# A change to a kernel

A Trainium2 kernel in raw Bass. Each change is traced through the code before it is run; then its result is given, and at the end why.

## The inputs

The reference program's inputs, by name, type and shape:

~~~text
L0_attn_x: float32 [1, 4096, 256]
L0_attn_w_qkv: float32 [768, 256]
L0_attn_w_conv1: float32 [256]
L0_ffn_centroids: float32 [8, 256]
L0_ffn_ln_g: float32 [8, 256]
L0_ffn_ln_b: float32 [8, 256]
L0_ffn_w1: float32 [8, 1024, 256]
L0_ffn_b1: float32 [8, 1024]
L0_ffn_w2: float32 [8, 256, 1024]
L0_ffn_b2: float32 [8, 256]
L1_attn_Wq: float32 [256, 256]
L1_attn_bq: float32 [256]
L1_attn_Wk: float32 [256, 256]
L1_attn_bk: float32 [256]
L1_attn_Wv: float32 [256, 256]
L1_attn_bv: float32 [256]
L1_attn_Wo: float32 [256, 256]
L1_attn_bo: float32 [256]
L1_ffn_gamma: float32 [256]
L1_ffn_wq: float32 [2048, 256]
L1_ffn_keys: float32 [8, 64, 2, 128]
L1_ffn_table_down: float32 [16384, 256]
L1_ffn_table_up: float32 [16384, 256]
~~~

## The kernel

This version passes the check below. Parts that the changes do not touch are left out, as marked.

~~~python
import numpy as np
import concourse.bass as bass
from concourse import mybir
from contextlib import ExitStack
F32, F16, BF16 = mybir.dt.float32, mybir.dt.float16, mybir.dt.bfloat16
U32, I32 = mybir.dt.uint32, mybir.dt.int32
ALU = mybir.AluOpType
ACT = mybir.ActivationFunctionType
AXX = mybir.AxisListType.X
P = 128
N = 4096
C = 256
NT = N // P
CC = C // P
EPS = 1e-5
E = 8
# ... lines 17 to 22 left out
FACTOR, KEPT = 2 * C, 2 * C + 4
BLANK, L0_GROUPS = 4, 4
BLANKS = -(-ET // BLANK)
class Chain:
# ... lines 27 to 39 left out
    def leave(self, steps):
        assert self.n == self.per_step, (self.n, self.per_step)
# ... lines 42 to 52 left out
def l0_prepare(nc, mem, d, m):
# ... lines 54 to 56 left out
    raw, xn, second = m.rows[:, :, C:2 * C], m.xn, m.rows[:, :, 0:C]
# ... lines 58 to 60 left out
    sd2, r2 = m.rows[:, :, SCALE], m.r2
# ... lines 62 to 76 left out
    with nc.Block() as block:
# ... lines 78 to 90 left out
        def _(pool):
# ... lines 92 to 104 left out
            nc.gpsimd.iota(m.rows[:, :, NUMBER].bitcast(I32), [[P, NT]], base=0, channel_multiplier=1
# ... lines 106 to 110 left out
        def _(pe):
            mm = nc.tensor.matmul
            def turn(g):
                pe.wait_ge(xn_made, g + 1)
                for h in range(HALVES):
                    for c in range(CC):
                        if g:
                            pe.wait_ge(*copied(g - 1, h, c))
                        for j in range(4):
                            last = nc.tensor.transpose(bank[CC * h + c][:, j * P:(j + 1) * P],
                                                       m.xn[:, g * T + 4 * h + j, c * P:(c + 1) * P], m.ident[:, :])
                        last.then_inc(m.turned, 1)
# ... lines 123 to 132 left out
            turn(0)
# ... lines 134 to 139 left out
            for g in range(G):
                if g + 1 < G:
                    turn(g + 1)
# ... lines 143 to 205 left out
def l0_route(nc, mem, d, m):
# ... lines 207 to 212 left out
    scan, first = t.sb("scan", [P, E, NT + 1]), t.sb("first_place", [P, E, NT + 1])
# ... lines 214 to 235 left out
    with nc.Block() as block:
        @block.vector
        def _(vec):
# ... lines 239 to 257 left out
            nc.vector.tensor_tensor(m.rows[:, :, TOKEN], m.tok[:, :], t_n[:, :], ALU.mult)
            ch.wait()
            ch.link(nc.vector.tensor_tensor(m.rows[:, :, PULL], m.sig[:, :], m.r2[:, :], ALU.mult))
# ... lines 261 to 271 left out
            ch.link(nc.vector.tensor_tensor(first[:, :, :], scan[:, :, :], tot[:, :, :], ALU.subtract))
            ch.link(nc.vector.tensor_tensor(rank[:, :, :], rank[:, :, :],
                                            first[:, :, 0:NT].rearrange("p e t -> p t e"), ALU.add))
# ... lines 275 to 327 left out
        def _(pe):
            mm = nc.tensor.matmul
            def token_sum(weight, lo=0, hi=NT):
                for i in range(lo, hi):
                    last = mm(ps_c[0:1, 0:C], weight(i), m.xn[:, i, :], start=(i == 0), stop=(i == NT - 1))
                if hi == NT:
# ... lines 334 to 387 left out
        def _(pool):
            pool.wait_ge(placed, 1)
            pool.wait_ge(m.blanked, 16 * BLANKS)
            for i in range(NT):
                nc.gpsimd.indirect_dma_start(
                    out=d["sorted_x"], out_offset=bass.IndirectOffsetOnAxis(ap=m.place[:, i:i + 1], axis=0),
                    in_=m.rows[:, i, :], in_offset=None).then_inc(scattered, 16)
            pool.wait_ge(scattered, 16 * NT)
    t.ctx.close()
def l0_experts(nc, mem, d, m):
    t = Memory(nc, mem.sems)
    B, R, S = 4, 6, 6
# ... lines 400 to 407 left out
    rows = [t.sb(f"x1_rows{b}", [P, KEPT]) for b in range(S)]
    number = t.sb("token_number", [P, S], I32)
    stats, mv = t.sb("stats1", [P, S, 6]), t.sb("mv1", [P, S, 2])
    sd, r1, half, v2, sd2 = (t.sb(f"x1_{n}", [P, S]) for n in ("sd", "r1", "half", "v2", "sd2"))
# ... lines 412 to 430 left out
    one = lambda a, j: a[:, j % S:j % S + 1]
    with nc.Block() as block:
# ... lines 433 to 452 left out
        def _(pe):
            mm = nc.tensor.matmul
            def turn(j):
                pe.wait_ge(xs_in[j % 3], 16 * (j // 3 + 1))
                if j >= 2:
                    pe.wait_ge(shifted, j - 1)
                for c in range(CC):
                    last = nc.tensor.transpose(ps_t[j % 2][:, c * P:(c + 1) * P], xs[j % R][:, c * P:(c + 1) * P],
                                               m.ident[:, :])
                last.then_inc(turned, 1)
            def first(j):
# ... lines 464 to 482 left out
            turn(0)
            first(0)
            turn(1)
            for j in range(ET):
                if j + 1 < ET:
                    first(j + 1)
                if j + 2 < ET:
                    turn(j + 2)
                second(j)
        @block.vector
        def _(vec):
# ... lines 494 to 525 left out
            def residual(j):
                out = rows[j % S]
                vec.wait_ge(gated, j + 1)
                if j >= S:
                    vec.wait_ge(*landed(j - S))
                nc.vector.tensor_copy(number[:, j % S:j % S + 1], xs[j % R][:, NUMBER:NUMBER + 1].bitcast(I32)
# ... lines 532 to 536 left out
                ch.link(nc.vector.bn_stats(stats[:, j % S, :], out[:, 0:C]))
                nc.vector.bn_aggr(mv[:, j % S, :], stats[:, j % S, :]).then_inc(var_given, 1)
            def normalise(j):
                out = rows[j % S]
                vec.wait_ge(sd_given, j + 1)
                ch.link(nc.vector.reciprocal(one(r1, j), one(sd, j)))
                ch.link(nc.vector.tensor_tensor(one(half, j), mv[:, j % S, 1:2], one(r1, j), ALU.mult))
                nc.vector.tensor_tensor(one(v2, j), one(half, j), one(r1, j), ALU.mult).then_inc(v2_given, 1)
                nc.vector.tensor_scalar(out[:, C:2 * C], out[:, 0:C], mv[:, j % S, 0:1], one(r1, j),
                                        ALU.subtract, ALU.mult).then_inc(xn_made, 1)
            def unit(j):
                vec.wait_ge(sd2_given, j + 1)
                ch.link(nc.vector.tensor_scalar(one(sd2, j), one(sd2, j), 1e-12, float(C) ** -0.5, ALU.max, ALU.mult))
                nc.vector.reciprocal(rows[j % S][:, FACTOR:FACTOR + 1], one(sd2, j)).then_inc(r2_given, 1)
            for b in range(S):
                ch.start(nc.vector.memset(rows[b][:, FACTOR:KEPT], 0.0))
# ... lines 553 to 555 left out
            shift(0)
            relu(0)
            shift(1)
            for j in range(ET + 3):
                if j + 1 < ET:
                    relu(j + 1)
                if j + 2 < ET:
                    choose(j + 2)
                    shift(j + 2)
                if 1 <= j <= ET:
                    residual(j - 1)
                if 2 <= j <= ET + 1:
                    normalise(j - 2)
                if 3 <= j:
                    unit(j - 3)
                if j < ET:
                    gate_input(j)
        @block.scalar
        def _(act):
            def relu(j):
                act.wait_ge(chosen, j + 1)
                act.wait_ge(up_a, j + 1)
                for f in range(4, FC):
                    last = nc.scalar.activation(h[j % 2][:, f, :], ps_h[j % 2][:, 1, (f - 4) * P:(f - 3) * P],
                                                ACT.Relu, bias=tab[j % B][:, 2 * CC + f:2 * CC + f + 1])
                last.then_inc(relu_a, 1)
            def gate(j):
                act.wait_ge(given, j + 1)
                nc.scalar.activation(y[j % 3][:, :], y[j % 3][:, :], ACT.Silu, scale=scalar(j, SCALE)).then_inc(gated, 1)
            def deviation(j):
                act.wait_ge(var_given, j + 1)
                nc.scalar.activation(one(sd, j), mv[:, j % S, 1:2], ACT.Sqrt, bias=m.eps[:, :]).then_inc(sd_given, 1)
            def norm(j):
                act.wait_ge(v2_given, j + 1)
                nc.scalar.activation(one(sd2, j), one(v2, j), ACT.Sqrt, scale=float(C)).then_inc(sd2_given, 1)
            relu(0)
            for j in range(ET + 3):
                if 1 <= j <= ET:
                    gate(j - 1)
                if j + 1 < ET:
                    relu(j + 1)
                if 2 <= j <= ET + 1:
                    deviation(j - 2)
                if 3 <= j:
                    norm(j - 3)
        @block.gpsimd
        def _(pool):
            for j in range(ET):
                pool.wait_ge(numbered, j + 1)
                pool.wait_ge(made, j + 1)
                pool.wait_ge(xn_made, j + 1)
                pool.wait_ge(r2_given, j + 1)
                if j >= 2:
                    pool.wait_ge(*landed(j - 2))
                nc.gpsimd.indirect_dma_start(
                    out=d["rows1"], out_offset=bass.IndirectOffsetOnAxis(
                        ap=number[:, j % S:j % S + 1], axis=0),
                    in_=rows[j % S][:, :], in_offset=None
                ).then_inc(stored[j % 2], 16)
            for j in (ET - 2, ET - 1):
                pool.wait_ge(*landed(j))
    t.ctx.close()
H = 16
HD = C // H
PAIRS = H // 2
QB = 512
NQ = N // QB
QT = QB // P
GK = 2
ROWS = 64
SPEC = 32
NSPEC = 6
LO = SPEC + NSPEC
MASKED = -1e30
MSCALE = 256.0
GROUPS = sum(GK * (q + 1) for q in range(NQ))
# ... lines 632 to 637 stand in the diff
    def __init__(self, mem, name, per, credit=0):
        self.sem, self.per, self.credit = mem.sem(name), per, credit
    def at(self, i, k):
        return i * self.per + (self.credit + k)
def load_head(sp, d, m, p, u, hd):
    heads = d["kq16"].rearrange("w s (h e) n -> w s h e n", e=HD)
    ka, qa = m.ka[u], m.qa[u]
    r0 = hd * ROWS
    h = bass.ds(2 * p + hd, 1)
    for which, dst, order in ((0, ka, (0, 1, 0)), (1, qa, (0, 0, 1))):
        for half, r in zip(order, (0, HD, LO)):
            sp.dma_start(dst[r0 + r:r0 + r + HD, :], heads[which, half, h, :, :]
                         ).then_inc(m.pair_loaded[u].sem, 16)
    sp.dma_start(ka[r0 + SPEC:r0 + LO, :], d["kspec"][h, :, :]).then_inc(m.pair_loaded[u].sem, 16)
    sp.dma_start(qa[r0 + SPEC:r0 + LO, :], d["qspec"]).then_inc(m.pair_loaded[u].sem, 16)
def load_pair(sp, d, m, p, u):
    for hd in range(2):
        load_head(sp, d, m, p, u, hd)
def l1_project(nc, mem, d, m):
    t = Memory(nc, mem.sems)
    wv, bv = t.sb("wv", [P, CC, C]), t.sb("bv", [P, C])
    wkq, bkq = t.sb("wkq", [P, 2, CC, C]), t.sb("bkq", [P, 2, CC])
    x32 = [t.sb(f"x32_{b}", [P, QB]) for b in range(2)]
    BATCH = NQ // 2
    halves = [t.sb(f"halves{b}", [P, 2, BATCH * QB], F16) for b in range(2)]
    ps = [t.ps(f"ps_v{b}", [P, 2, C]) for b in range(4)]
    ps_kq = [t.ps(f"ps_kq{b}", [P, QB]) for b in range(4)]
    TG = NT // 4
    kept_rows = d["rows1"][0:N, :].rearrange("(t p) c -> p t c", p=P)
    rows_in = lambda g: (m.rows_in[g], 16 * (2 if g < L0_GROUPS else 1))
    turned = lambda g, c, kind: (m.turned, CC * (TG * (1 + kind) + g) + c + 1)
    copied = lambda g, c, kind: (m.copied[c], TG * (1 + kind) + g + 1)
    wv_in, wkq_in, attn_in = mem.sem("wv_in"), mem.sem("wkq_in"), mem.sem("attention_constants_in")
    summed, added = mem.sem("v_summed"), mem.sem("v_added")
    factors_in, united = mem.sem("x1_factors_in"), mem.sem("xg_rows_made")
    scaled, projected, biased = mem.sem("query_bias_scaled"), mem.sem("kq_projected"), mem.sem("kq_biased")
    high, split = mem.sem("kq_high_given"), mem.sem("kq_split")
    kept = [mem.sem(f"kq_kept{b}") for b in range(2)]
    steps = [(w, c, q) for c in range(CC) for w in range(2) for q in range(NQ)]
    unit_at = [3 * g + 2 for g in range(TG)]
    with nc.Block() as block:
        @block.sync
        def _(sp):
            for g in range(TG):
                sp.dma_start(m.held[:, 4 * g:4 * g + 4, :], kept_rows[:, 4 * g:4 * g + 4, C:2 * C]).then_inc(m.rows_in[g], 16)
            for dst, src in m.attn_loads:
                sp.dma_start(dst, src).then_inc(attn_in, 16)
            sp.dma_start(m.factor[:, :, :], kept_rows[:, :, FACTOR:KEPT]).then_inc(factors_in, 16)
            for n in range(0, len(steps), BATCH):
                w, c, q = steps[n]
                b = n // BATCH % 2
                sp.wait_ge(split, n + BATCH)
                sp.dma_start(d["kq16"][w, :, c * P:(c + 1) * P, q * QB:(q + BATCH) * QB].rearrange("s r n -> r s n"),
                             halves[b][:, :, :]).then_inc(kept[b], 16)
                if n == len(steps) // 2:
                    sp.wait_ge(kept[0], 16 * len(steps) // BATCH // 4)
                    sp.wait_ge(kept[1], 16 * len(steps) // BATCH // 4)
                    load_head(sp, d, m, 0, 0, 0)
                elif n == len(steps) // 2 + BATCH:
                    load_head(sp, d, m, 0, 0, 1)
            sp.wait_ge(attn_in, 16 * len(m.attn_loads))
            for b in range(2):
                sp.wait_ge(kept[b], 16 * len(steps) // BATCH // 2)
        @block.gpsimd
        def _(pool):
            parts = [(m.vall[:, :, :, HD:HD + 1], 1.0), (m.stage[:, :, :], 0.0), (m.from_one[:, :, :], 1.0),
                     (m.from_masked[:, :, :], MASKED), (m.below_one[:, :, :], 1.0), (m.below_masked[:, :, :], MASKED)]
            for u in range(2):
                parts += [(m.vpair[u][:, :, :, HD:], 0.0)]
            for k, (part, value) in enumerate(parts):
                nc.gpsimd.memset(part, value).then_inc(added, 1)
                pool.wait_ge(added, k + 1)
            for hd in range(2):
                r = slice(hd * ROWS, (hd + 1) * ROWS)
                for mask in (m.from_one, m.from_masked):
                    nc.gpsimd.affine_select(out=mask[r, :, :], in_=mask[r, :, :], compare_op=ALU.is_ge, fill=0.0, base=0,
# ... lines 714 to 723 left out
        def _(pe):
            def turn(g):
                pe.wait_ge(*rows_in(g))
                for c in range(CC):
                    if g >= 2:
                        pe.wait_ge(*copied(g - 2, c, 0))
                    for j in range(4):
                        last = nc.tensor.transpose(ps_kq[(CC * g + c) % 4][:, j * P:(j + 1) * P],
                                                   m.held[:, 4 * g + j, c * P:(c + 1) * P], m.ident[:, :])
                    last.then_inc(m.turned, 1)
            def values(g):
                for c in range(CC):
                    pe.wait_ge(*copied(g // 2, c, 0))
                if g >= 4:
                    pe.wait_ge(m.v_free, g - 3)
                for j in range(2):
                    i = 2 * g + j
                    for c in range(CC):
                        last = nc.tensor.matmul(ps[g % 4][:, j, :], m.xnT[:, c, i * P:(i + 1) * P], wv[:, c, :],
                                                start=(c == 0), stop=(c == CC - 1))
                last.then_inc(summed, 1)
# ... lines 745 to 756 left out
            for g in range(2):
                turn(g)
            pe.wait_ge(wv_in, 16 * 2)
            for g in range(TG):
                values(2 * g)
                values(2 * g + 1)
                if g + 2 < TG:
                    turn(g + 2)
# ... lines 765 to 807 left out
                                     scale=(float(HD) ** -0.5 if w else 1.0)).then_inc(biased, 1)
                if n in unit_at:
                    if n == unit_at[0]:
                        act.wait_ge(factors_in, 16)
                    unite(unit_at.index(n))
                if n - 4 in unit_at:
                    take_unit(act, lambda o, i, k: nc.scalar.activation(o, i, ACT.Identity, scale=k),
                              unit_at.index(n - 4), 1)
        @block.vector
        def _(vec):
            def add_bias(g):
                vec.wait_ge(summed, g + 1)
                nc.vector.tensor_tensor(
                    m.vall[:, 2 * g:2 * g + 2, :, 0:HD],
                    ps[g % 4][:, :, :].rearrange("p j (h e) -> p j h e", h=H),
                    bv[:, :].rearrange("p (h e) -> p h e", h=H).unsqueeze(1).broadcast_to([P, 2, H, HD]),
                    ALU.add).then_inc(m.v_free, 1)
            for g in range(2):
                take(vec, nc.vector.tensor_copy, g, 0)
            vec.wait_ge(wv_in, 16 * 2)
            vec.wait_ge(wkq_in, 16 * 4)
            nc.vector.tensor_scalar(bkq[:, 1, :], bkq[:, 1, :], float(HD) ** -0.5, None, ALU.mult).then_inc(scaled, 1)
            for g in range(TG):
                add_bias(2 * g)
                add_bias(2 * g + 1)
                if g + 2 < TG:
                    take(vec, nc.vector.tensor_copy, g + 2, 0)
            for n, (w, c, q) in enumerate(steps):
                b = n // BATCH % 2
                hold = halves[b]
                cols = slice(q % BATCH * QB, (q % BATCH + 1) * QB)
                vec.wait_ge(biased, n + 1)
                if n % BATCH == 0 and n >= 2 * BATCH:
                    vec.wait_ge(kept[b], 16 * (n // BATCH // 2))
                nc.vector.tensor_copy(hold[:, 0, cols], x32[n % 2][:, :]).then_inc(high, 1)
                vec.wait_ge(high, n + 1)
                nc.vector.tensor_tensor(hold[:, 1, cols], x32[n % 2][:, :], hold[:, 0, cols],
                                        ALU.subtract).then_inc(split, 1)
                if n - 4 in unit_at:
                    take_unit(vec, lambda o, i, k: nc.vector.tensor_scalar(o, i, k, None, ALU.mult),
                              unit_at.index(n - 4), 0)
    t.ctx.close()
def l1_attention(nc, mem, d, m):
    t = Memory(nc, mem.sems)
    pT = [t.sb(f"pT{b}", [P, GK, QB]) for b in range(4)]
    o_sb = [t.sb(f"o_sb{b}", [P, QB]) for b in range(2)]
    mxc = [t.sb(f"mxc{b}", [P, 2, QT, NQ]) for b in range(2)]
    mx = t.sb("mx", [P, 2, QT])
    rden = t.sb("rden", [P, QT, 2])
    abias = [t.sb(f"abias_pair{u}", [P, 2, GK * NQ]) for u in range(2)]
    gates = mem.sem("attention_gates")
    st = t.ps("st", [P, 2, GK, QB])
    sq = t.ps("sq", [P, 2, QB])
    o4 = t.ps("o4", [P, QB])
    misc = t.ps("misc", [P, 512])
    turned = misc[:, 0:256].bitcast(F16).rearrange("p (a q) -> p a q", a=QT)
    picked = misc[:, 256:256 + QT * 2 * (HD + 1)].rearrange("p (a h e) -> p a h e", a=QT, h=2)
    c_load = m.pair_loaded
    c_vp = Count(mem, "pair_values_copied", 2)
    c_sq = Count(mem, "scores_for_maxima", CHUNKS)
    c_max = Count(mem, "maxima_taken", CHUNKS, 2)
    c_stage = Count(mem, "maxima_staged", NQ)
    c_turn = Count(mem, "maxima_transposed", NQ)
    c_rows = Count(mem, "maxima_rows_in", NQ)
    c_st = Count(mem, "scores_ready", SLOTS)
    c_exp = Count(mem, "exponentials_ready", SLOTS, 2)
    c_pv = Count(mem, "exponentials_used", GROUPS, GROUPS + 2)
    c_osb = Count(mem, "block_copied", NQ, 1)
    c_pick = Count(mem, "block_picked", NQ, 2)
    c_att = Count(mem, "block_normalised", NQ, 1)
    chain = mem.sem("attention_chain")
    blocks = [[(a, k) for a in range(QT) for k in range(b + 1)] for b in range(NQ)]
    chunks = [(b, hd, a, k) for b in range(NQ) for x in range(0, len(blocks[b]), 2) for hd in (1, 0)
              for a, k in blocks[b][x:x + 2]]
    slots = [(b, g, hd) for b in range(NQ) for g in range(GK * (b + 1)) for hd in range(2)]
    first_slot = {b: slots.index((b, 0, 0)) for b in range(NQ)}
# ... lines 884 to 903 stand in the diff
                return (b - 1) % NQ, b == 0
        return None
    with nc.Block() as block:
        @block.sync
        def _(sp):
            for p in range(1, PAIRS):
                sp.wait_ge(c_pv.sem, c_pv.at(p, -GROUPS))
                load_pair(sp, d, m, p, p % 2)
            for b in range(2):
                sp.wait_ge(m.xg_kept[b], 16 * CC * (NT // 8))
        @block.gpsimd
        def _(pool):
            def prepare(p, u):
                pool.wait_ge(c_pv.sem, c_pv.at(p, -GROUPS))
                pool.sem_inc(gates, 1)
                nc.gpsimd.tensor_copy(m.vpair[u][:, :, :, 0:HD + 1],
                                      m.vall[:, :, bass.ds(2 * p, 2), :]).then_inc(c_vp.sem, 1)
                nc.gpsimd.tensor_copy(abias[u][:, :, :], m.abias[:, bass.ds(2 * p, 2), :]).then_inc(c_vp.sem, 1)
            for p in range(PAIRS):
                prepare(p, p % 2)
        @block.scalar
        def _(act):
            def exponential(p, u, s):
                b, g, hd = slots[s]
                q0 = QB // 2 if g == GK * b + 1 else 0
                if s == 0:
                    act.wait_ge(c_vp.sem, c_vp.at(p, c_vp.per))
                act.wait_ge(c_st.sem, c_st.at(p, s + 1))
                act.wait_ge(c_pv.sem, c_pv.at(p, s // 2 - 1))
                kt = g - GK * b + GK * (NQ - 1)
                nc.scalar.activation(pT[s % 4][:, :, q0:], st[:, s % 2, :, q0:], ACT.Exp,
                                     bias=abias[u][:, hd, kt:kt + 1]).then_inc(c_exp.sem, 1)
            def take_rows(p, u, b):
                act.wait_ge(c_turn.sem, c_turn.at(p, b + 1))
                for hd in range(2):
                    r = hd * ROWS + SPEC
                    last = nc.scalar.copy(
                        m.qa[u][r:r + NSPEC, b * QB:(b + 1) * QB].rearrange("p (a q) -> p a q", a=QT),
                        turned[r:r + NSPEC, :, :])
                last.then_inc(c_rows.sem, 1)
            def copy_block(p, b):
                act.wait_ge(c_pv.sem, c_pv.at(p, GK * (b + 1) * (b + 2) // 2))
# ... lines 946 to 958 stand in the diff
            act.sem_inc(c_exp.sem, c_exp.credit)
            act.sem_inc(c_osb.sem, c_osb.credit)
            for b in early:
                take_rows(0, 0, b)
            for s in range(LEAD):
                slot(0, 0, s, began=False)
            act.dma_start(*m.down_load).then_inc(m.tables_in, 16)
            for p in range(PAIRS):
                for s in range(LEAD, LEAD + SLOTS):
                    slot(p, p % 2, s)
        @block.vector
        def _(vec):
            ch = Chain(vec, chain)
            def stage_maxima(p, b, step):
                hi = m.stage[:, :, :].rearrange("p a (h r) -> p h a r", h=2)
                if step == 0:
                    vec.wait_ge(c_max.sem, c_max.at(p, chunks_end[b]))
                    ch.start(nc.vector.tensor_reduce(mx[:, :, :], mxc[b % 2][:, :, :, 0:b + 1], AXX, ALU.max))
                elif step == 1:
                    ch.wait()
                    ch.start(nc.vector.scalar_tensor_tensor(
                        mx[:, :, :], mx[:, :, :], -1.0 / MSCALE,
                        m.start[:, bass.ds(2 * p, 2), b:b + 1].broadcast_to([P, 2, QT]), ALU.mult, ALU.add))
                elif step == 2:
                    vec.wait_ge(c_turn.sem, c_turn.at(p, b))
                    ch.wait()
                    if b == 0:
                        for hd in range(2):
                            last = nc.vector.tensor_copy(
                                m.stage[:, :, hd * ROWS + SPEC + 2:hd * ROWS + SPEC + 4],
                                m.slopes[:, bass.ds(2 * p + hd, 1), :].broadcast_to([P, QT, 2]))
                        ch.start(last)
                    ch.start(nc.vector.tensor_copy(hi[:, :, :, SPEC], mx[:, :, :]))
                else:
# ... lines 993 to 1001 stand in the diff
                        vec.wait_ge(c_sq.sem, c_sq.at(pp, n + 1))
# ... lines 1003 to 1009 stand in the diff
                ch.start(nc.vector.reciprocal(rden[:, :, :], picked[:, :, :, HD]))
            def normalise(p, b):
                ch.wait()
                nc.vector.tensor_tensor(
                    m.att[:, b * QT:(b + 1) * QT, bass.ds(2 * HD * p, 2 * HD)].rearrange("p a (h e) -> p a h e", h=2),
# ... lines 1015 to 1033 stand in the diff
                for s in range(LEAD, LEAD + SLOTS):
                    slot(p, s)
# ... lines 1036 to 1044 stand in the diff
                    w = (a + 1) * P if k == b else QB
                    if n == 0:
                        pe.wait_ge(c_load[uu].sem, c_load[uu].at(p // 2, 16 * LOADS))
                    pe.wait_ge(c_max.sem, c_max.at(p, n - 1))
                    q = b * QB + a * P
                    used, half = slice(hd * ROWS, hd * ROWS + LO + HD), slice(hd * ROWS, (hd + 1) * ROWS)
                    last = mm(sq[:, n % 2, 0:w], m.qa[uu][used, q:q + P], m.ka[uu][used, k * QB:k * QB + w],
                              start=True, stop=(k < b))
                    if k == b:
                        for y in range(2):
                            last = mm(sq[:, n % 2, a * P:w], m.below_one[half, y, :], m.from_masked[half, y, :],
                                      start=False, stop=(y == 1))
                    last.then_inc(c_sq.sem, 1)
            def scores(p, u, s, j):
                b, g, hd = slots[s]
                q0 = QB // 2 if g == GK * b + 1 else 0
                used, half = slice(hd * ROWS, hd * ROWS + LO + HD), slice(hd * ROWS, (hd + 1) * ROWS)
                if j == 0:
                    if g == 0 and hd == 0:
                        pe.wait_ge(c_rows.sem, c_rows.at(p, b + 1))
                    pe.wait_ge(c_exp.sem, c_exp.at(p, s - 1))
                kt = GK * g + j
                r = kt - QT * b
                last = mm(st[:, s % 2, j, q0:], m.ka[u][used, kt * P:(kt + 1) * P],
                          m.qa[u][used, b * QB + q0:(b + 1) * QB], start=True, stop=(r < 0))
                if r >= 0:
                    w = (r + 1) * P - q0
                    for y in range(2):
                        last = mm(st[:, s % 2, j, q0:q0 + w], m.from_one[half, y, :], m.below_masked[half, y, QB - w:],
                                  start=False, stop=(y == 1))
                if j == GK - 1:
                    last.then_inc(c_st.sem, 1)
            def weighted(p, u, s, part):
                b, g, _ = slots[s]
                q0 = QB // 2 if g == GK * b + 1 else 0
                split = g < GK * b + 1
                if part and not split:
                    return
                lo, hi = (part * QB // 2, (part + 1) * QB // 2) if split else (q0, QB)
                if part == 0:
                    pe.wait_ge(c_exp.sem, c_exp.at(p, s + 2))
                if g == 0:
                    if b == 0:
                        pe.wait_ge(c_vp.sem, c_vp.at(p, c_vp.per))
                    pe.wait_ge(c_osb.sem, c_osb.at(p, b))
                for hd in range(2):
                    for j in range(GK):
                        r = (GK * hd + j) * 32
                        last = mm(o4[r:r + 32, lo:hi], m.vpair[u][:, GK * g + j, hd, :], pT[(s + hd) % 4][:, j, lo:hi],
                                  start=(g == 0 and part == 0), stop=(g == GK * b + 1))
                if hi == QB:
                    last.then_inc(c_pv.sem, 1)
            def turn(p, b):
                pe.wait_ge(c_rows.sem, c_rows.at(p, b))
                pe.wait_ge(c_stage.sem, c_stage.at(p, b + 1))
                for a in range(QT):
                    last = nc.tensor.transpose(turned[:, a, :], m.stage[:, a, :], m.ident16[:, :])
                last.then_inc(c_turn.sem, 1)
            def pick(p, b, rows, part):
                if part == 0:
                    pe.wait_ge(c_osb.sem, c_osb.at(p, b + 1))
                    pe.wait_ge(c_att.sem, c_att.at(p, b))
                pe.wait_ge(c_rows.sem, rows)
                for a in range(part * QT // 2, (part + 1) * QT // 2):
                    last = mm(misc[:, 256 + a * 2 * (HD + 1):256 + (a + 1) * 2 * (HD + 1)],
                              o_sb[b % 2][:, a * P:(a + 1) * P], m.pick[:, :], start=True, stop=True)
# ... lines 1111 to 1122 stand in the diff
                elif s0 < 0 and began:
# ... lines 1124 to 1147 stand in the diff
                for s in range(LEAD, LEAD + SLOTS):
                    slot(p, s)
    t.ctx.close()
def layer1(nc, mem, sems, d, m):
    c = Memory(nc, sems)
    m.gamma, m.factor = c.sb("gamma", [P, CC]), c.sb("factor", [P, NT, KEPT - FACTOR])
    m.xgT = [c.sb(f"xgT{b}", [P, CC, QB]) for b in range(2)]
    m.xg_kept = [mem.sem(f"xg_kept{b}") for b in range(2)]
    m.vall = c.sb("vall", [P, NT, H, HD + 1])
    m.vpair = [c.sb(f"vpair{u}", [P, NT, 2, 32]) for u in range(2)]
    m.ka = [c.sb(f"ka{u}", [P, N], F16) for u in range(2)]
    m.qa = [c.sb(f"qa{u}", [P, N], F16) for u in range(2)]
    m.stage = c.sb("stage", [P, QT, P], F16)
    m.slopes = c.sb("slopes", [P, H + 2, 2], F16)
    m.start = c.sb("start", [P, H + 2, NQ])
    m.abias = c.sb("abias", [P, H, GK * NQ])
    m.ident16 = c.sb("ident16", [P, P], F16)
    m.from_one, m.from_masked = c.sb("from_one", [P, 2, P], BF16), c.sb("from_masked", [P, 2, P], BF16)
    m.below_one, m.below_masked = c.sb("below_one", [P, 2, P], BF16), c.sb("below_masked", [P, 2, QB], BF16)
    m.pick = c.sb("pick", [P, 2 * (HD + 1)])
    m.v_free = mem.sem("v_bank_free")
    m.pair_loaded = [Count(mem, f"pair{u}_loaded", 16 * LOADS) for u in range(2)]
    m.attn_loads = [(m.slopes[:, :, :], d["slopes"]), (m.start[:, :, :], d["start"]), (m.abias[:, :, :], d["abias"]),
                    (m.ident16[:, :], d["ident16"]), (m.pick[:, :], d["pick"])]
    l1_project(nc, mem, d, m)
    l1_attention(nc, mem, d, m)
    c.ctx.close()
PH = 8
KEYS = 64
TOP = 16
TABLE_ROWS = KEYS * KEYS
JJ = 32
RL = 16
JL = 8
HIGH, LOW, MINUS = TOP, TOP + 1, 9
RUNS = [(a, TOP // (a + 1)) for a in range(TOP)]
CAND = sum(n for _, n in RUNS)
FIRST = [sum(n for _, n in RUNS[:a]) for a in range(TOP)]
LOWEST = -3.0e38
HB = 4
PB = 16
def lookup_weights(nc, mem, d, m):
    t = Memory(nc, mem.sems)
    wq = t.sb("wq", [P, 2 * PH, C])
    keys = t.sb("keys", [P, 2 * PH, KEYS])
    ps = [t.ps(f"ps_wk{c}", [P, 2 * PH * KEYS]) for c in range(CC)]
    w_in, done, copied = mem.sem("lookup_in"), mem.sem("keys_joined"), mem.sem("keys_copied")
    with nc.Block() as block:
        @block.sync
        def _(sp):
            sp.dma_start(wq[:, :, :], d["pwq"].rearrange("(g p) c -> p g c", p=P)).then_inc(w_in, 16)
            sp.dma_start(keys[:, :, :], d["keysT"]).then_inc(w_in, 16)
            sp.dma_start(m.first[:, :, :], d["first"]).then_inc(w_in, 16)
            sp.dma_start(m.rank[:, :, :], d["rank"]).then_inc(w_in, 16)
            sp.dma_start(m.scaled[:, :, :], d["scaled"]).then_inc(w_in, 16)
            sp.dma_start(m.iota[:, :], d["iota"]).then_inc(w_in, 16)
            sp.wait_ge(w_in, 16 * 6)
        @block.tensor
        def _(pe):
            pe.wait_ge(w_in, 16 * 6)
            for c in range(CC):
                for g in range(2 * PH):
                    last = nc.tensor.matmul(ps[c][:, g * KEYS:(g + 1) * KEYS], wq[:, g, c * P:(c + 1) * P],
                                            keys[:, g, :], start=True, stop=True)
                last.then_inc(done, 1)
        @block.vector
        def _(vec):
            for c in range(CC):
                vec.wait_ge(done, c + 1)
                nc.vector.tensor_copy(m.wk[:, c, :], ps[c][:, :]).then_inc(copied, 1)
    t.ctx.close()
def l1_output(nc, mem, d, m):
    t = Memory(nc, mem.sems)
    G = NT // 4
    wo, bo = t.sb("wo", [P, CC, C]), t.sb("bo", [P, C])
    wq, keys = t.sb("wq", [P, 2 * PH, C]), t.sb("keys", [P, 2 * PH, KEYS])
# ... lines 1224 to 1228 left out
    turns = mem.sem("att_transposed")
# ... lines 1230 to 1234 left out
    with nc.Block() as block:
        @block.sync
        def _(sp):
# ... lines 1238 to 1241 left out
            sp.dma_start(m.first[:, :, :], d["first"]).then_inc(consts_in, 16)
# ... lines 1243 to 1252 left out
        def _(pe):
            def turn(g):
                for c in range(CC):
                    if g >= 2:
                        pe.wait_ge(copied[c], g - 1)
                    for j in range(4):
                        last = nc.tensor.transpose(turned[:, g % 2, c, j * P:(j + 1) * P],
                                                   m.att[:, 4 * g + j, c * P:(c + 1) * P], m.ident[:, :])
                    last.then_inc(turns, 1)
# ... lines 1262 to 1271 left out
            turn(0)
            pe.wait_ge(wo_in, 32)
            for g in range(G):
                if g + 1 < G:
                    turn(g + 1)
# ... lines 1277 to 1286 left out
        def copy_turned(eng, copy, g, c):
            eng.wait_ge(turns, CC * g + c + 1)
# ... lines 1289 to 1313 left out
def lookup_experts(nc, mem, d, m):
    t = Memory(nc, mem.sems)
    xs, xh = t.sb("xs_t", [P, CC, P]), t.sb("xh_t", [P, CC, P])
    S = t.sb("S", [P, 2 * PH, KEYS])
# ... lines 1318 to 1331 left out
    B = t.sb("B", [P, 2, P, JJ], F16)
# ... lines 1333 to 1368 left out
    c_rows = Count(mem, "residual_rows_in", 32)
# ... lines 1370 to 1376 left out
    def wait(eng, c, i, k):
        v = c.at(i, k)
# ... lines 1379 to 1384 left out
    def run(eng, step, first=0):
        for i in range(first, 3):
# ... lines 1387 to 1391 left out
    with nc.Block() as block:
        @block.sync
        def _(sp):
# ... lines 1395 to 1397 left out
            def step(i, peeled):
# ... lines 1399 to 1404 left out
                if finish:
                    wait(sp, c_k, i - 2, 0)
                    sp.dma_start(x1[:, :], x1_t[:, bass.ds(i - 2, 1), :]).then_inc(c_rows.sem, 16)
                    sp.dma_start(s1[:, :], s1_t[:, bass.ds(i - 2, 1), :]).then_inc(c_rows.sem, 16)
# ... lines 1409 to 1412 left out
        def _(pe):
# ... lines 1414 to 1416 left out
            def sims(i, lo, hi):
                if lo == 0:
                    wait(pe, c_xs, i, 16)
                    wait(pe, c_S, i - 1, 1)
                for part in range(lo, hi):
                    h, c = divmod(part, CC)
                    last = mm(ps_s[:, h * 512:(h + 1) * 512], xs[:, c, :], m.wk[:, c, h * 512:(h + 1) * 512],
                              start=(c == 0), stop=(c == CC - 1))
                if hi == 2 * CC:
                    last.then_inc(c_sims.sem, 1)
            def pick(i, lo, hi):
                for g in range(lo, hi):
# ... lines 1429 to 1502 left out
        def _(act):
# ... lines 1504 to 1507 left out
            def copy_sims(i):
                wait(act, c_sims, i, 1)
                wait(act, c_val, i - 1, 1)
                nc.scalar.copy(S[:, :, :], ps_s[:, :].rearrange("p (g k) -> p g k", k=KEYS)).then_inc(c_S.sem, 1)
# ... lines 1512 to 1550 left out
        def _(pool):
            def step(i, peeled):
                keys, spread, finish, ahead, close = stages(i, peeled)
                if close:
                    wait(pool, c_oc, i - 3, 1)
                    wait(pool, c_rows, i - 3, 32)
# ... lines 1557 to 1573 left out
        def _(vec):
# ... lines 1575 to 1595 left out
            def find(i, fill, split_before):
# ... lines 1597 to 1599 left out
                for g in G2:
                    last = v.max(out=val[:, g, 0:8], in_=S[:, g, :])
                ch.link(last)
                vec.sem_inc(gates, 1)
                for g in G2:
                    v.max_index(out=idx[:, g, 0:8], in_max=val[:, g, 0:8], in_values=S[:, g, :])
                    last = v.match_replace(out=S[:, g, :], in_to_replace=val[:, g, 0:8], in_values=S[:, g, :],
# ... lines 1607 to 1609 left out
                for g in G2:
                    last = v.max(out=val[:, g, 8:16], in_=S[:, g, :])
                ch.link(last)
                vec.sem_inc(gates, 1)
                for g in G2:
                    last = v.max_index(out=idx[:, g, 8:16], in_max=val[:, g, 8:16], in_values=S[:, g, :])
                ch.link(last)
                vec.sem_inc(c_val.sem, 1)
                for a, n, rows in ((0, 16, 1), (1, 8, 1), (2, 5, 1), (3, 4, 1), (4, 3, 1), (5, 2, 3), (8, 1, 8)):
                    o = cand[:, :, FIRST[a]:FIRST[a] + n * rows].rearrange("p h (r n) -> p h r n", n=n)
                    last = v.tensor_tensor(
                        o, val[:, 0:PH, a:a + rows].unsqueeze(3).broadcast_to([P, PH, rows, n]),
                        val[:, PH:, 0:n].unsqueeze(2).broadcast_to([P, PH, rows, n]), ALU.add)
# ... lines 1623 to 1648 left out
                v.tensor_tensor(past[:, :, :], pos16[:, :].unsqueeze(1).broadcast_to([P, TOP, P]),
                                m.first[:, :, :], ALU.is_ge).then_inc(c_past.sem, 1)
# ... lines 1651 to 1662 left out
            def apply(i, lo, hi):
                if lo == 0:
                    wait(vec, c_g, i, NH)
                for g in range(lo, hi):
# ... lines 1667 to 1689 left out
            def part(f, tile, base, links, *more):
                ch.n, ch.base = 0, base
                f(tile, *more)
                assert ch.n == links, (f, ch.n)
# ... lines 1694 to 1713 left out
def rest(nc, mem, sems, d, m):
# ... lines 1715 to 1725 left out
    m.first, m.rank = a.sb("first", [P, TOP, P], F16), a.sb("ranks", [P, TOP, P], F16)
# ... lines 1727 to 1734 left out
def build(nc, d):
    with ExitStack() as sems:
# ... lines 1737 to 1750 left out
        m.xn, m.rows = three.sb("xn", [P, NT, C]), three.sb("rows", [P, NT, SORTED])
# ... lines 1752 to 1773 left out
def extra_inputs(host, w, _np):
# ... lines 1775 to 1782 left out
    def halves(a):
        hi = a.astype(f16)
        return hi, (a - hi.astype(f32)).astype(f16)
# ... lines 1786 to 1788 left out
    start = (slope[:, None] * (_np.arange(NQ) * QB) / MSCALE).astype(f32)[again]
    host["start"] = _np.broadcast_to(start, (P, H + 2, NQ))
    rel = (_np.arange(GK * NQ) - GK * (NQ - 1)) * (GK * P)
# ... lines 1792 to 1814 left out
    host["first"] = over_choices(FIRST)
# ... lines 1816 to 1854 left out
~~~

## The check

Each version is built for the chip and then run in the instruction-level simulator with its race detector on. The run must end, and the outputs must be finite and agree with the reference within bounds. A version can fail by a data race, a semaphore race, a deadlock, NaN or inf, wrong values, a read of memory that it has not written, or a refusal by the build. The simulator fills memory that was never written with NaN and refuses most reads of bytes that still belong to an earlier tile. The race detector takes semaphore waits and drains, with what follows from them, as order. Queue order serves between TensorE's matmuls and transposes, except in the row-tile case below; on another engine it does not order a compute instruction's write after an earlier compute instruction's read, whatever the distance. It also counts as data races, when nothing orders them, two engines on one PSUM bank and 32-partition quadrant, reads included; two matmuls from different row tiles of one tiling mode into one bank and quadrant; and two Pool instructions in which different Q7 cores both read or both write the same 16 partitions, the cores being counted from each operand's start partition. A wait on an engine's compute instruction covers its earlier compute instructions. Most reads of SBUF or PSUM bytes last written under another tensor's name are refused, padding included.

## Change 1, to the kernel above

~~~diff
--- before.py
+++ after.py
@@ -632,6 +632,7 @@
 SLOTS = 2 * GROUPS
 CHUNKS = sum(2 * QT * (q + 1) for q in range(NQ))
 AHEAD = 2 * QT * NQ + 20
+AT_START = 40
 LEAD = 7
 LOADS = 16
 class Count:
@@ -884,20 +885,25 @@
     chunks_end = [2 * QT * (b + 1) * (b + 2) // 2 for b in range(NQ)]
     def where(p, u, s, length):
         return (p, u, s) if s < length else (p + 1, 1 - u, s - length)
-    def turn_slot(b, nxt):
-        return (chunks_end[b] + nxt * CHUNKS - AHEAD + 1) // 2 + TURN
-    def turn_at(s):
+    TOTAL = PAIRS * SLOTS + LEAD
+    maxima_until = [min(AT_START + 2 * (S + 1) + (S + 1) // 2, AHEAD + 2 * (S + 1)) for S in range(TOTAL)]
+    def chunks_of(S):
+        return maxima_until[S - 1] if S else AT_START, maxima_until[S]
+    COPY, PICK, TURN = 1, 4, 6
+    early = [b for b in range(NQ) if chunks_end[b] + 8 <= AT_START]
+    turns = {}
+    for p in range(PAIRS):
         for b in range(NQ):
-            for nxt in range(2):
-                if turn_slot(b, nxt) == s:
-                    return b, nxt
-        return None
-    def turns_until(s):
-        return sum(turn_slot(b, nxt) <= s for b in range(NQ) for nxt in range(2))
+            if p or b not in early:
+                S = next(S for S in range(TOTAL) if maxima_until[S] >= p * CHUNKS + chunks_end[b]) + TURN
+                if S % SLOTS in {f + PICK + 1 for f in first_slot.values()}:
+                    S += 1
+                assert S not in turns and S < p * SLOTS + first_slot[b]
+                turns[S] = p, b
+    def turns_until(S):
+        return len(early) + sum(x <= S for x in turns)
     def picks_before(s):
         return sum(first_slot[b] + PICK < s for b in range(NQ)) - 1
-    COPY, PICK, TURN = 1, 4, 5
-    early = [b for b in range(NQ) if turn_slot(b, 0) < 0]
     def block_before(s, lag):
         for b, s0 in first_slot.items():
             if s0 + lag == s:
@@ -946,13 +952,12 @@
                 act.wait_ge(c_pick.sem, c_pick.at(p, b - 1))
                 nc.scalar.copy(o_sb[b % 2][:, :], o4[:, :]).then_inc(c_osb.sem, 1)
             def slot(p, u, s, began=True):
+                S = p * SLOTS + s
                 p, u, s = where(p, u, s, SLOTS)
                 if p < PAIRS:
                     exponential(p, u, s)
-                turn = turn_at(s)
-                if turn and p + turn[1] < PAIRS:
-                    b, nxt = turn
-                    take_rows(p + nxt, u ^ nxt, b)
+                if S in turns:
+                    take_rows(turns[S][0], turns[S][0] % 2, turns[S][1])
                 done = block_before(s, COPY)
                 if done and (began if done[1] else p < PAIRS):
                     copy_block(p - 1 if done[1] else p, done[0])
@@ -993,9 +998,9 @@
                     ch.wait()
                     nc.vector.tensor_tensor(hi[:, :, :, SPEC + 1], mx[:, :, :], hi[:, :, :, SPEC],
                                             ALU.subtract).then_inc(c_stage.sem, 1)
-            def maxima(p, lo, hi):
+            def maxima(lo, hi):
                 for x in range(lo, hi):
-                    pp, _, n = where(p, 0, x, CHUNKS)
+                    pp, n = divmod(x, CHUNKS)
                     b, hd, a, k = chunks[n]
                     w = (a + 1) * P if k == b else QB
                     if pp < PAIRS:
@@ -1003,7 +1008,7 @@
                         nc.vector.tensor_reduce(mxc[b % 2][:, hd, a, k:k + 1], sq[:, n % 2, 0:w], AXX,
                                                 ALU.max).then_inc(c_max.sem, 1)
                     since = n - chunks_end[b - 1] if b else n
-                    if since < 4 and (pp < PAIRS if b else x >= CHUNKS):
+                    if since < 4 and (pp < PAIRS if b else pp):
                         stage_maxima(pp if b else pp - 1, (b - 1) % NQ, since)
             def denominators(p, b):
                 vec.wait_ge(c_pick.sem, c_pick.at(p, b + 1))
@@ -1015,19 +1020,19 @@
                     picked[:, :, :, 0:HD], rden[:, :, :].unsqueeze(3).broadcast_to([P, QT, 2, HD]),
                     ALU.mult).then_inc(c_att.sem, 1)
             def slot(p, s, began=True):
+                lo, hi = chunks_of(p * SLOTS + s)
                 p, _, s = where(p, 0, s, SLOTS)
-                x = AHEAD + 2 * s
-                maxima(p, x, x + 1)
+                maxima(lo, lo + 1)
                 done = block_before(s, PICK + 2)
                 if done and (began if done[1] else p < PAIRS):
                     normalise(p - 1 if done[1] else p, done[0])
-                maxima(p, x + 1, x + 2)
+                maxima(lo + 1, hi)
                 done = block_before(s, PICK + 1)
                 if done and (began if done[1] else p < PAIRS):
                     denominators(p - 1 if done[1] else p, done[0])
             vec.sem_inc(c_max.sem, c_max.credit)
             vec.sem_inc(c_att.sem, c_att.credit)
-            maxima(0, 0, AHEAD)
+            maxima(0, AT_START)
             for s in range(LEAD):
                 slot(0, s, began=False)
             for p in range(PAIRS):
@@ -1036,9 +1041,10 @@
         @block.tensor
         def _(pe):
             mm = nc.tensor.matmul
-            def maxima_scores(first, lo, hi):
+            def maxima_scores(lo, hi):
                 for x in range(lo, hi):
-                    p, uu, n = where(first, first % 2, x, CHUNKS)
+                    p, n = divmod(x, CHUNKS)
+                    uu = p % 2
                     if p == PAIRS:
                         continue
                     b, hd, a, k = chunks[n]
@@ -1111,12 +1117,13 @@
                 if part:
                     last.then_inc(c_pick.sem, 1)
             def slot(first, s, began=True):
+                S = first * SLOTS + s
                 p, uu, n = where(first, first % 2, s, SLOTS)
                 live = p < PAIRS
-                x = AHEAD + 2 * s
+                lo, hi = chunks_of(S)
                 if live:
                     scores(p, uu, n, 0)
-                maxima_scores(first, x, x + 1)
+                maxima_scores(lo, lo + 1)
                 s0 = n - 3 - (n % 2 == 0)
                 if s0 >= 0 and live:
                     weighted(p, uu, s0, int(n % 2 == 0))
@@ -1124,24 +1131,23 @@
                     weighted(p - 1, 1 - uu, s0 + SLOTS, int(n % 2 == 0))
                 if live:
                     scores(p, uu, n, 1)
-                turned_now = turn_at(n)
-                if turned_now and p + turned_now[1] < PAIRS:
+                if S in turns:
                     pe.wait_ge(c_att.sem, c_att.at(p, picks_before(n)))
-                    turn(p + turned_now[1], turned_now[0])
-                maxima_scores(first, x + 1, x + 2)
+                    turn(*turns[S])
+                maxima_scores(lo + 1, hi)
                 for part in range(2):
                     done = block_before(n, PICK + part)
                     if done and (began if done[1] else live):
-                        rows = min(c_rows.at(p, turns_until(n)), c_rows.at(PAIRS, 0))
+                        rows = c_rows.at(0, turns_until(S))
                         pick(p - 1 if done[1] else p, done[0], rows, part)
             pe.sem_inc(c_pv.sem, c_pv.credit)
             pe.sem_inc(c_pick.sem, c_pick.credit)
             rest_from = 0
             for b in early:
-                maxima_scores(0, rest_from, chunks_end[b] + 8)
+                maxima_scores(rest_from, chunks_end[b] + 8)
                 turn(0, b)
                 rest_from = chunks_end[b] + 8
-            maxima_scores(0, rest_from, AHEAD)
+            maxima_scores(rest_from, AT_START)
             for s in range(LEAD):
                 slot(0, s, began=False)
             for p in range(PAIRS):
~~~

### Trace

1. The hunks in order.
 - Constant `AT_START = 40`.
 - `maxima_until`, `chunks_of`, `early` and a dict `turns` over global slots S replace `turn_slot`/`turn_at`; `TURN` goes from 5 to 6.
 - ACT `slot`: `take_rows` is driven by `turns[S]`, touching bank `misc` and `m.qa`.
 - DVE `maxima(lo, hi)`: global chunk index via `divmod`; `sq`, `mxc`, `c_sq`, `c_max`.
 - The staging guard `x >= CHUNKS` becomes `pp`.
 - DVE `slot` and prologue use `chunks_of` and `AT_START`.
 - PE `maxima_scores(lo, hi)` by `divmod`, with `uu = p % 2`.
 - PE `slot`: `turn(*turns[S])`, and the `rows` count for `pick`.
 - PE prologue ends at `AT_START`.
 No buffer or semaphore is new.

2. Constants. NQ=8, QT=4, GROUPS=72, SLOTS=144, CHUNKS=288, AHEAD=84. `chunks_end` = 8, 24, 48, 80, 120, 168, 224, 288; `first_slot` = 0, 4, 12, 24, 40, 60, 84, 112. TOTAL = 8·144+7 = 1159. The largest S used is 7·144+150 = 1158, so `maxima_until[S]` stays in range.

3. Chunk ranges. S=0 gives (40, 42), S=1 (42, 45), S=3 (47, 50). The branches of `min` meet at S=87: 40+176+44 = 260 = 84+176. After that each slot gives two chunks. The ranges join without gap or overlap and hold at least two, so `lo + 1 <= hi`. The last `until` is 84+2318 = 2402, past 2304. There `divmod` gives p=8, PE takes `continue`, and DVE skips under `pp < PAIRS`. PE and DVE call the same function of S, so their order of chunks agrees.

4. Does staging of the last block survive? At x=2304, b=0 and pp=8, so the guard gives `stage_maxima(7, 7, since)`. At x=0..3, pp=0 is false, as intended. At x=288 it stages (0, 7). The guard equals the removed one.

5. `early`: 8+8=16 and 24+8=32 are at most 40, while 48+8=56 is not, so [0, 1]. PE issues chunks 0–15, `turn(0,0)`, 16–31, `turn(0,1)`, 32–39. DVE staging of block 0 ends at chunk 11. PE chunk n needs only chunks through n-2 reduced, so PE gets to 16. DVE step 2 of block 1, at chunk 26, waits for `c_turn` 1, which the first turn gives. `turn(0,1)` waits `c_rows` 1, from ACT's early loop. This start closes.

6. `turns` for p=0. b=2: first S with until ≥ 48 is 3 (50); +6 = 9, which is `first_slot[1]+PICK+1`, so 10 < 12. b=3: until[15]=80, S=21 < 24. b=4: until[31]=120, S=37 < 40. b=5: S=51+6=57 < 60. b=6: 73+6=79 < 84. b=7: 101+6=107 < 112. Pair 1: 111, 119, 131, 147, 167, 191, 219, 251; 251 < 256. Later pairs repeat at +144, the last being 1115. Slots are distinct and rise in (p, b) order, the order the cumulative counts of `c_turn`, `c_rows` and `c_stage` need. None of the residues 111, 119, 131, 3, 23, 47, 75, 107 lies in the bump set {5, 9, 17, 29, 45, 65, 89, 117}. The asserts hold.
 The old formula gives the same slots from S=107 on: (288-84+1)//2+5 = 107.

7. Can a turn wait for a stage that PE has yet to feed? Block 2 stages at chunks 48–51; until[4]=52, turn at 10. Block 3 needs chunk 83; until[17]=85, turn at 21. Block 7 needs 291; until[103]=292, turn at 107. All feeds precede the turn.
 The reverse wait is DVE step 2 on `c_turn.at(p, b)`. Block 3's step 2 is at chunk 82; turn 2 is at S=10 (until 67). Block 7's is at 290; turn 6 is at S=79 (until 240). The tight one is pair 1 block 0: step 2 at chunk 298 waits for turn (0,7). In slot 107, lo=298: PE issues chunk 298, which needs reductions through 296 only, then turns. DVE reaches those before step 2, so no cycle.

8. Bank `misc` is shared by PE turns, ACT `take_rows`, PE picks and DVE `picked` reads. The Trainium skill's PSUM page says different engines on one bank and quadrant collide, reads included. Is the order kept at new slot 10? `picks_before(10)` counts 4 and 8, less one = 1, so PE waits `c_att.at(0,1)` = 2: credit 1 plus block 0's normalise. DVE does that normalise in slot 10 after chunk `lo`, which PE issued before its wait; the pick it needs was issued in slots 8 and 9. The wait is met, and it orders PE's transposes after DVE's reads.
 Slot 9 would have turned between the two pick parts and waited for an unfinished pick; the bump avoids exactly that. At 21 the count asks blocks 0–1 (normalised in slot 18), at 37 block 2 (30), at 57 block 3 (46), at 79 block 4 (66).

9. After a turn, ACT reads `turned`; may a pick overlap it? `rows = c_rows.at(0, turns_until(S))`, a global count since `c_rows` has credit 0. Pick at S=8 and 9 waits 2; at S=16, 3. It counts turns in the same slot too, which PE has already issued. The final value is 2+62 = 64 = 8·8, reachable. DVE reads come after `c_pick`, hence after those rows were taken.

10. ACT: exponential(S) comes before `take_rows`. PE issues both `scores` calls of slot S before its turn. At S=10 the exponential needs four groups used; `weighted(6, part 1)` is issued in PE slot 10 before the turn. Closed. Scores of block 2 at slot 12 wait `c_rows` 3, from ACT slot 10; block 7 at 112 wait 8, from 107.

11. `m.qa` hazard: `take_rows` writes block b's columns. PE maxima read only those of the block being scored, all of b finished before its stage, and `c_turn` orders the write. The buffer `turns[S][0] % 2` matches `uu = p % 2`; S=111 writes qa[1], loaded because chunk 288 waited on `c_load`.

12. DVE's own reuse. `mx` of the next block is written at step 0 after waiting `c_max` through reductions issued after the previous step 3, and a wait covers earlier instructions. `mxc[b % 2]` read at step 0 is closed by step 1's `ch.wait()` before block b+2 writes it. Three chunks in a slot do not alter chunk order. The body of `Chain` is left out; its calls are unchanged. `sq` banks alternate by n%2, and 288 is even, so parity carries across pairs.

13. Weighing: no fault is found. The riskiest new access is the transposes into `misc` at S=10 beside DVE's read of `picked`; `pe.wait_ge(c_att.sem, c_att.at(p, picks_before(n)))` closes it, and the bump keeps it satisfiable. The arithmetic is unchanged, only the pace in the first pair. The forecast is a pass.

Verdict before the run: it passes the check (chance of passing: 92 in 100).

### Result

The version passed the check. It also gave the right result on a Trainium2 chip.

## Why change 1 passed

A near version deadlocked:

~~~text
DeadlockException: Deadlock detected!
simulate(): machine quiescent with 19 timeline(s) still parked — deadlock:
  core 0 I-11108: parked on SemWait { wait: SyncWait { sync_type: semaphore, id: 194, ant_name: Some("scores_for_maxima"), wait_mode: sem_ge_imm, wait_value: Some(64), wait_reg: None }, receive_overhead_ns: 7 }
  core 0 I-16702: parked on SemWait { wait: SyncWait { sync_type: semaphore, id: 204, ant_name: Some("block_normalised"), wait_mode: sem_ge_imm, wait_value: Some(2), wait_reg: None }, receive_overhead_ns: 12 }
[cut]
~~~

From that version to this one:

~~~diff
--- before.py
+++ after.py
@@ -897,4 +897,6 @@
             if p or b not in early:
                 S = next(S for S in range(TOTAL) if maxima_until[S] >= p * CHUNKS + chunks_end[b]) + TURN
+                if S % SLOTS in {f + PICK + 1 for f in first_slot.values()}:
+                    S += 1
                 assert S not in turns and S < p * SLOTS + first_slot[b]
                 turns[S] = p, b
~~~

The weak place is the turn of block 2 in pair 0. `maxima_until[3]` is 50, the first value to reach 48, so with `TURN` 6 the slot is 9, which is `first_slot[1] + PICK + 1`. There PE turns before issuing part 1 of the pick of block 0. `picks_before(9)` is 1, so PE waits for `c_att.at(0, 1)`, which is 2. That normalise follows `denominators`, which waits for `c_pick`; beyond its starting credit only part 1 increments `c_pick`, and PE issues part 1 after the wait. `S += 1` moves the turn to slot 10, where both parts have been issued. No other turn falls in the set 5, 9, 17, 29, 45, 65, 89, 117.

The near version lacks these two lines. Its message fits: `block_normalised` at 2 is the turn's wait. `scores_for_maxima` at 64 is the wait for chunk 63: slot 9 covers chunks 62 to 64, and PE issues only 62 before the turn. DVE thus never reaches `denominators`, and `normalise` comes only in slot 10. The ids name no engine and the message is cut, but the semaphore names settle the engines: only `vec` waits on `c_sq`, and only `pe` waits on `c_att`.

The rule comes from the code: an in-order stream must not wait for something that depends on its own later instruction.

The trace in hindsight. The forecast was right. Step 8 decided it: it put the turn at slot 10, showed that `c_att` 2 can be met there, and stated that slot 9 "would have turned between the two pick parts and waited for an unfinished pick", which is what the near run shows. Step 6 supplied the slots, and its list of turns against the bump set recounts correctly. Step 12 rested on the left-out body of `Chain`; the pass settles that doubt for the simulator, and the chip run gave the right result.

To carry over. When a schedule of in-order work is recomputed, check each moved wait that counts finished work for whether part of that work is issued later on the same engine, as here between the two parts of `pick`.
